# A change to a kernel

A Trainium2 kernel in raw Bass. Each change is traced through the code before it is run; then its result is given, and at the end why.

## The inputs

From the reference program:

~~~python
kernel_name = 'mk_adaln_d1_jaxref_r2_8bb737'
~~~

The reference program's inputs, by name, type and shape:

~~~text
L0_attn_x: float32 [8, 1024, 512]
L0_attn_time_decay: float32 [512]
L0_attn_time_first: float32 [512]
L0_attn_time_mix_key: float32 [1, 1, 512]
L0_attn_time_mix_value: float32 [1, 1, 512]
L0_attn_time_mix_receptance: float32 [1, 1, 512]
L0_attn_Wk: float32 [512, 512]
L0_attn_Wv: float32 [512, 512]
L0_attn_Wr: float32 [512, 512]
L0_attn_Wo: float32 [512, 512]
L0_attn_bo: float32 [512]
L0_ffn_w_gate: float32 [1408, 512]
L0_ffn_w_up: float32 [1408, 512]
L0_ffn_w_down: float32 [512, 1408]
L0_c: float32 [8, 512]
L0_wmod: float32 [512, 3072]
~~~

## The kernel

This version passes the check below. Parts that the changes do not touch are left out, as marked.

~~~python
import numpy as np
import concourse.bass as bass
from concourse import mybir
from contextlib import ExitStack
B, S, H, I = 8, 1024, 512, 1408
P = 128
BLOCK = 16
TILES = B * S // P
SEQ = S // P
KC = H // P
IC = I // P
CH = 2 * P
HALF = I // 2
NB, NBH = H // BLOCK, HALF // BLOCK
PIECE = HALF // 2
MODS = 6
EPS = 1e-5
SX, SW = 16.0, 256.0
SQ = 32.0
TIE = 1.0 + 2.0 ** -21
TINY = 1e-12
C0 = float(round(1.1 * 2 ** 22))
CS_ROOT = float(np.float32(np.sqrt(0.19 * 2 ** 22)))
FIRST, LOOPED = 2, 7
def rwkv_swiglu_kernel(nc, x, time_decay, time_first, share_k, share_v, share_r, wk, wv, wr, wo, bo,
                       w_gate, w_up, w_down, c, wmod, out, mod_dram):
    nc.disable_value_cache = True
    F32, F16, BF16 = mybir.dt.float32, mybir.dt.float16, mybir.dt.bfloat16
    ALU = mybir.AluOpType
    ACT = mybir.ActivationFunctionType
    AX = mybir.AxisListType
# ... lines 32 to 34 left out
    with ctx:
        def sb(name, shape, dt):
            return ctx.enter_context(nc.sbuf_tensor(name, shape, dt))
        def sem(name):
            return ctx.enter_context(nc.semaphore(name))
        w_gu = sb("w_gu", [P, KC, 2, 2, I], F16)
        w_dn = sb("w_dn", [P, 2, IC, H], F16)
        w_pr = sb("w_pr", [P, 4, 2, KC, H], F16)
        tab = sb("tab", [P, 5, H], F32)
        a_mod = sb("a_mod", [P, 2, KC, B], F32)
        a_now = sb("a_now", [P, 3, 2, KC, B], F32)
        a_before = sb("a_before", [P, 3, 2, KC, B], F32)
        mixw = sb("mixw", [P, 3, KC], F32)
        decay = sb("decay", [P, KC], F32)
        bonus = sb("bonus", [P, KC], F32)
        id32 = sb("id32", [P, P], F32)
        id16 = sb("id16", [P, P], F16)
        mhalf = sb("mhalf", [P, 1], F32)
        zcol = sb("zcol", [P, 3 * KC], F32)
        xa = sb("xa", [P, 2, H], F32)
# ... lines 55 to 58 left out
        before = sb("before", [P, 3, KC, P + 1], F32)
        ek = sb("ek", [P, 2, CH], F32)
        ekv = sb("ekv", [P, 2, CH], F32)
        th = sb("th", [P, 2, CH], F32)
# ... lines 63 to 66 left out
        x2 = sb("x2", [P, 4, H], F32)
        st2 = sb("st2", [P, 16], F32)
        hx = sb("hx", [P, H], F32)
        hxl = sb("hxl", [P, 2, H], F16)
# ... lines 71 to 73 left out
        sq = sb("sq", [P, HALF], BF16)
        sqx = sb("sqx", [P, H], BF16)
        nq = sb("nq", [P, HALF], F16)
        sg = sb("sg", [P, 2, PIECE], F32)
        h2 = sb("h2", [P, 2, HALF], F32)
        h2l = sb("h2l", [P, 2, 2, HALF], F16)
        h2T = sb("h2T", [P, 2, IC, P], F16)
        amax = sb("amax", [P, 3, NBH], F32)
        inv = sb("inv", [P, 3, NBH], F32)
        sneg = sb("sneg", [P, 3, NBH], F32)
        shi = sb("shi", [P, 3, NBH], BF16)
        slo = sb("slo", [P, 3, NBH], F16)
        bank = [ctx.enter_context(nc.psum_tensor(f"bank{i}", [P, 512], F32)) for i in range(8)]
# ... lines 87 to 93 stand in the diff
        mod_t, mod_v = sem("mod_t"), sem("mod_v")
        mod_out = sem("mod_out")
        pr_in = [sem(f"pr_in{n}") for n in range(4)]
        pr_t, pr_s, pr_v = sem("pr_t"), sem("pr_s"), sem("pr_v")
# ... lines 98 to 104 stand in the diff
        tab_in = sem("tab_in")
        gb_in = sem("gb_in")
        stored = [sem(f"stored{n}") for n in range(4)]
        ln1_v, ln1_p, ln1_s, ln1_t = (sem(n) for n in ("ln1_v", "ln1_p", "ln1_s", "ln1_t"))
# ... lines 109 to 132 left out
        def reg(eng, value):
            if not isinstance(value, int):
                value = eng.to_reg(value)
                apart(eng)
            return value
        def nth(eng, s, turn, k=None):
# ... lines 139 to 161 left out
        def transpose_h2(s, part):
            rows = h2l[:, :, :, :].rearrange("p a h n -> p a (h n)")
            for n in range(8 * part, min(8 * part + 8, 2 * IC)):
                at, k, a = (n % 8) * P, n // 2, n % 2
                last = nc.tensor.transpose(bank16[1 + part][:, at:at + P], rows[:, a, k * P:(k + 1) * P], id16[:, :])
            last.then_inc(s, 1)
# ... lines 168 to 173 stand in the diff
            if past(later(n, -2)):
                sp.wait_ge(ln1_t, nth(sp, ln1_t, later(n, -2)))
            sp.dma_start(xa[:, n[1] % 2, :], tile_of(xt, n)).then_inc(xa_in[n[1] % 2], 16)
        def ln1_stats(dve, n):
            dve.wait_ge(xa_in[n[1] % 2], came(dve, n, 2))
            if past(later(n, -1)):
                dve.wait_ge(ln1_p, nth(dve, ln1_p, later(n, -1)))
            nc.vector.bn_stats(st1[:, 0:6], xa[:, n[1] % 2, :]).then_inc(ln1_v, 1)
            aggregate(dve, st1, ln1_v, count(ln1_v, n, 1))
        def ln1_factors(pool, n):
            pool.wait_ge(ln1_v, nth(pool, ln1_v, n))
            if past(later(n, -1)):
                pool.wait_ge(ln1_s, nth(pool, ln1_s, later(n, -1)))
            norm_factors(pool, st1, ln1_p, lambda k: count(ln1_p, n, k))
        def ln1_normal(act, n):
            act.wait_ge(ln1_p, nth(act, ln1_p, n))
            nc.scalar.activation(xa[:, n[1] % 2, :], xa[:, n[1] % 2, :], ACT.Identity, scale=st1[:, 9:10],
                                 bias=st1[:, 11:12]).then_inc(ln1_s, 1)
        def ln1_transpose(pe, n):
            pe.wait_ge(ln1_s, nth(pe, ln1_s, n))
            if past(later(n, -1)):
                pe.wait_ge(hT_s, nth(pe, hT_s, later(n, -1)))
            for k in range(KC):
                last = nc.tensor.transpose(ps_t[:, k * P:(k + 1) * P], xa[:, n[1] % 2, k * P:(k + 1) * P], id32[:, :])
            last.then_inc(ln1_t, 1)
        def slot(n):
            return 2 if n[1] % 2 else (n[1] // 2) % 2
        def ln1_last(act, n):
            if past(later(n, -1)):
                act.wait_ge(mix_v, nth(act, mix_v, later(n, -1)))
            if n[1] % SEQ == 0:
                nc.scalar.copy(before[:, :, :, 0:1], zcol[:, :].rearrange("p (m k n) -> p m k n", m=3, n=1)).then_inc(hT_s, 1)
            else:
                act.wait_ge(hT_s, nth(act, hT_s, later(n, -1)))
                nc.scalar.copy(before[:, :, :, 0:1], before[:, :, :, P:P + 1]).then_inc(hT_s, 1)
# ... lines 209 to 215 left out
        def ln1_before(act, n, m):
            act.wait_ge(hT_s, nth(act, hT_s, n, 1))
            ln1_share(act, n, before[:, :, :, 1:P + 1], a_before, m)
        def ln1_now(act, n, m):
            if past(later(n, -1)):
                act.wait_ge(kinl_p, nth(act, kinl_p, later(n, -1), m + 1))
            ln1_share(act, n, now, a_now, m)
# ... lines 223 to 230 left out
        def plain(v):
            return v.rearrange("p (g i j) -> p g i j", j=BLOCK, i=2)
        def plain_scale(v):
            return v.rearrange("p (g i) -> p g i", i=2).unsqueeze(3).to_broadcast([P, v.shape[1] // 2, 2, BLOCK])
        def to_pairs(v):
            return v.rearrange("p (g j i) -> p g i j", j=BLOCK, i=2)
        def paired(v):
            return v.rearrange("p (g j i) -> p g j i", j=BLOCK, i=2)
        def paired_scale(v):
            return v.rearrange("p (g i) -> p g i", i=2).unsqueeze(2).to_broadcast([P, v.shape[1] // 2, BLOCK, 2])
        def quantise(eng, k, src, raw, sq, nb, slot, hi, lo, s, done, tmp=None, grid=None, ready=None, pairs=False, inv_ps=None):
# ... lines 242 to 266 left out
        def square(dst, src):
            return nc.scalar.activation(dst, src, ACT.Square, scale=CS_ROOT)
        def scale_parts(eng, nb, slot, factor, s, done):
            n_, h_, l_ = sneg[:, slot, 0:nb], shi[:, slot, 0:nb], slo[:, slot, 0:nb]
            nc.gpsimd.tensor_scalar(n_, amax[:, slot, 0:nb], -factor / 6.0, -factor * TINY, ALU.mult, ALU.min).then_inc(s, 1)
            eng.wait_ge(s, reg(eng, done(1)))
# ... lines 273 to 281 stand in the diff
        def norm_factors(eng, st, s, done):
            nc.gpsimd.tensor_scalar(st[:, 8:9], st[:, 7:8], EPS, None, ALU.add).then_inc(s, 1)
            eng.wait_ge(s, reg(eng, done(1)))
            nc.gpsimd.tensor_tensor(st[:, 9:10], st[:, 8:9], mhalf[:, :], ALU.pow).then_inc(s, 1)
            eng.wait_ge(s, reg(eng, done(2)))
            nc.gpsimd.tensor_scalar(st[:, 11:12], st[:, 6:7], st[:, 9:10], -1.0, ALU.mult, ALU.mult).then_inc(s, 1)
        stage = mixed[:, :].bitcast(F32)
        wmod_tile = [x2[:, :, :], stage[:, 0:KC * H].rearrange("p (k n) -> p k n", k=KC)]
# ... lines 290 to 361 stand in the diff
                for n, (t, v) in enumerate(((id32, 0.0), (id16, 0.0), (mhalf, -0.5), (zcol, 0.0))):
                    nc.gpsimd.memset(t[:, :], v).then_inc(const_p, 1)
                for n, t in enumerate((id32, id16)):
# ... lines 365 to 452 stand in the diff
                def link(ins):
                    k[0] += 1
                    ins.then_inc(mod_v, 1)
                    dve.wait_ge(mod_v, k[0])
                def modulation(m):
                    to = (0, 1, 2, 4, 3, 5)[m]
                    dve.wait_ge(mod_t, m + 1)
                    row, src = modrow[to], bank[MOD_BANK[m]][0:B, :]
                    if m in (3, 4):
# ... lines 462 to 477 stand in the diff
                                                     mixw[:, m, :].unsqueeze(1).unsqueeze(3).to_broadcast([P, 2, KC, B]), ALU.mult))
# ... lines 479 to 553 stand in the diff
                        last.then_inc(mod_t, 1)
                    if j == MODS:
                        pe.wait_ge(mod_v, ROWS_DONE)
# ... lines 557 to 577 stand in the diff
                def step(g):
                    t, j = g
                    q, n2, n, o = (later(g, k) for k in (6, 2, 1, -1))
# ... lines 581 to 586 stand in the diff
                    if runs(n2) and (j + 2) % SEQ == 0:
                        if past(n):
                            sp.wait_ge(o_v, nth(sp, o_v, n, 1))
                            sp.wait_ge(bias_p, nth(sp, bias_p, n))
# ... lines 591 to 611 left out
                    transposes(1, 5, IC)
                    if runs(n):
                        if runs(g):
                            sp.wait_ge(gu_t, nth(sp, gu_t, g))
# ... lines 616 to 621 stand in the diff
            @block.gpsimd
            def _(pool):
                def low_inputs(n, inputs):
                    at = slot(n) * P
# ... lines 626 to 629 left out
                def step(g):
# ... lines 631 to 643 left out
                    if runs(p3):
                        cp, oc = (p3[1] // 2) % 2, 2 * (p3[1] % 2)
                        pool.wait_ge(rwh_s, nth(pool, rwh_s, p3))
                        nc.gpsimd.tensor_tensor(rw[:, cp, 1, oc:oc + 2, :], th[:, :, :], rw[:, cp, 0, oc:oc + 2, :],
                                                ALU.subtract).then_inc(rwl_p, 1)
                    if runs(q):
# ... lines 650 to 655 stand in the diff
                    if runs(n):
                        pool.wait_ge(xq_v, nth(pool, xq_v, n, 1))
                        scale_parts(pool, NB, 2, SQ, xq_p, lambda k: count(xq_p, n, k))
# ... lines 659 to 689 left out
            def _(act):
# ... lines 691 to 707 left out
                def step(g):
# ... lines 709 to 712 left out
                    if runs(p3):
# ... lines 714 to 717 left out
                        nc.scalar.copy(rw[:, cp, 0, oc:oc + 2, :], th[:, :, :]).then_inc(rwh_s, 1)
                    if runs(g):
# ... lines 720 to 725 stand in the diff
                    if runs(q):
                        ln1_normal(act, q)
# ... lines 728 to 747 left out
                    if runs(n2):
# ... lines 749 to 751 left out
                        nc.scalar.activation(to_pairs(hx[:, :]),
                                             plain(x2[:, n2[1] % 4, :]), ACT.Identity,
                                             scale=st2[:, 9:10], bias=st2[:, 11:12]).then_inc(o_s, 1)
# ... lines 755 to 760 stand in the diff
                def step(g):
                    t, j = g
                    o, n, n2, p4, n5, q = (later(g, k) for k in (-1, 1, 2, 4, 5, 6))
                    attn = ekv[:, :, :].rearrange("p u n -> p (u n)")
# ... lines 765 to 773 left out
                    if runs(o):
# ... lines 775 to 778 left out
                        nc.vector.scalar_tensor_tensor(fin[:, :], ps_o[:, :], 1.0 / (SQ * SW), tab[:, 4, :],
                                                       ALU.mult, ALU.mult).then_inc(fin_v, 1)
                    if runs(g):
                        gated(g, 0)
                    if runs(q):
# ... lines 784 to 789 stand in the diff
                            dve.wait_ge(hT_s, nth(dve, hT_s, n5))
                        dve.wait_ge(h2_v, nth(dve, h2_v, g, 2))
# ... lines 792 to 839 left out
                    if runs(p4):
                        wkv_product(p4)
                        for k in range(2):
# ... lines 843 to 848 stand in the diff
                    dve.wait_ge(sg_s, nth(dve, sg_s, g, i + 1))
                    nc.vector.scalar_tensor_tensor(h2[:, half, at:at + PIECE], bank[2 * (i % 2) + 1][:, 0:PIECE],
                                                   1.0 / (SQ * SW), sg[:, i % 2, :], ALU.mult, ALU.mult).then_inc(h2_v, 1)
# ... lines 852 to 882 left out
            def _(pe):
# ... lines 884 to 904 left out
                def gate_and_up(g, i):
# ... lines 906 to 909 left out
                    for w in range(2):
                        last = products(bank[2 * (i % 2) + w][:, 0:PIECE],
                                        [[xT[:, a, k, :] for a in range(2)] for k in range(KC)],
                                        [[w_gu[:, k, a, w, at:at + PIECE] for a in range(2)] for k in range(KC)])
                    last.then_inc(gu_t, 1)
                def step(g):
                    t, j = g
# ... lines 917 to 922 stand in the diff
                            pe.wait_ge(h2_v, nth(pe, h2_v, later(g, -1)))
                        for i in range(4):
# ... lines 925 to 928 left out
                    if runs(p):
# ... lines 930 to 936 left out
                        for m, dst in enumerate((ps_k, ps_v, ps_r)):
# ... lines 938 to 941 left out
                            for u in range(2):
                                ch = (oc + u) * P
                                last = products(dst[:, u * CH:(u + 1) * CH],
                                                [[w_pr[:, m, a, k, ch:ch + P] for a in range(2)] for k in range(KC)],
                                                [[pair[:, m, a, k] for a in range(2)] for k in range(KC)])
                            last.then_inc(kvr_t, 1)
                    if runs(q):
                        if runs(g):
                            pe.wait_ge(hq_v, nth(pe, hq_v, g, 12))
# ... lines 951 to 956 stand in the diff
                        down(g, 0, 5, 0)
                        down(g, 5, IC, 1)
                def down(g, first, end, part):
# ... lines 960 to 985 left out
    args.append(nc.dram_tensor("mod_dram", (B, 5, H), _mybir.dt.float32, kind="Internal").ap())
# ... lines 987 to 990 left out
~~~

## The check

Each version is built for the chip and then run in the instruction-level simulator with its race detector on. The run must end, and the outputs must be finite and agree with the reference within bounds. A version can fail by a data race, a semaphore race, a deadlock, NaN or inf, wrong values, a read of memory that it has not written, or a refusal by the build. The simulator fills memory that was never written with NaN and refuses most reads of bytes that still belong to an earlier tile. The race detector takes semaphore waits and drains, with what follows from them, as order. Queue order serves between TensorE's matmuls and transposes, except in the row-tile case below; on another engine it does not order a compute instruction's write after an earlier compute instruction's read, whatever the distance. It also counts as data races, when nothing orders them, two engines on one PSUM bank and 32-partition quadrant, reads included; two matmuls from different row tiles of one tiling mode into one bank and quadrant; and two Pool instructions in which different Q7 cores both read or both write the same 16 partitions, the cores being counted from each operand's start partition. A wait on an engine's compute instruction covers its earlier compute instructions. Most reads of SBUF or PSUM bytes last written under another tensor's name are refused, padding included.

## Change 1, to the kernel above

~~~diff
--- before.py
+++ after.py
@@ -87,7 +87,7 @@
         bank16 = [b[:, :].bitcast(F16) for b in bank]
         ps_k, ps_v, ps_r, ps_o, ps_t = bank[4], bank[5], bank[0], bank[6], bank[7]
         ps_inv = [ps_t[:, n * NBH:(n + 1) * NBH] for n in range(3)]
-        small_in = sem("small_in")
+        c_in, small_in = sem("c_in"), sem("small_in")
         wmod_in = [sem(f"wmod_in{n}") for n in range(2)]
         const_p = sem("const_p")
         silu_s = sem("silu_s")
@@ -98,7 +98,8 @@
         wg_in = [sem(f"wg_in{n}") for n in range(4)]
         wg_s, wg_v, wg_p, wg_t = (sem(n) for n in ("wg_s", "wg_v", "wg_p", "wg_t"))
         wg_c = sem("wg_c")
-        wd_in, wd_s, wd_v, wd_p, wd_t = (sem(n) for n in ("wd_in", "wd_s", "wd_v", "wd_p", "wd_t"))
+        wd_in = [sem(f"wd_in{n}") for n in range(2)]
+        wd_s, wd_v, wd_p, wd_t = (sem(n) for n in ("wd_s", "wd_v", "wd_p", "wd_t"))
         wd_c = sem("wd_c")
         xa_in = [sem(f"xa_in{n}") for n in range(2)]
         xr_in = [sem(f"xr_in{n}") for n in range(4)]
@@ -168,6 +169,8 @@
         def runs(turn):
             t, j = turn
             return not isinstance(t, int) or 0 <= j < TILES
+        def fills(turn):
+            return -5 <= turn[1] < KC - 5
         def later(turn, n):
             return turn[0], turn[1] + n
         def ln1_load(sp, n):
@@ -273,9 +276,31 @@
             nc.gpsimd.tensor_copy(h_, n_).then_inc(s, 1)
             eng.wait_ge(s, reg(eng, done(2)))
             nc.gpsimd.tensor_tensor(l_, n_, h_, ALU.subtract).then_inc(s, 1)
-        def times_scale(grid, nb, slot, hi, lo, s):
-            for part, scale in ((hi, shi), (lo, slo)):
-                nc.gpsimd.tensor_tensor(to_pairs(part), plain(grid), plain_scale(scale[:, slot, 0:nb]), ALU.mult).then_inc(s, 1)
+        def flat(v):
+            return v[:, :, :].rearrange("p a n -> p (a n)")
+        amax_w, inv_w, sneg_w, shi_w, slo_w = (flat(v) for v in (amax, inv, sneg, shi, slo))
+        def round_row(k, raw, row, r, a, sq, grid, s):
+            if k == 1:
+                ins = nc.vector.tensor_reduce(a, raw.rearrange("p (g j) -> p g j", j=BLOCK), AX.X, ALU.max,
+                                              apply_absolute_value=True)
+            elif k == 2:
+                ins = nc.vector.tensor_scalar(r, a, TIE / 6.0, TINY, ALU.mult, ALU.max)
+            elif k == 3:
+                ins = nc.vector.reciprocal(r, r)
+            elif k == 4:
+                ins = nc.vector.tensor_tensor(to_pairs(row), plain(raw), plain_scale(r), ALU.mult)
+            elif k == 5:
+                ins = nc.vector.scalar_tensor_tensor(row, sq, C0, row, ALU.add, ALU.add)
+            else:
+                ins = nc.vector.scalar_tensor_tensor(grid, sq, C0, row, ALU.add, ALU.subtract)
+            ins.then_inc(s, 1)
+        def row_scales(eng, blocks, s, done):
+            n_, h_, l_ = sneg_w[:, blocks], shi_w[:, blocks], slo_w[:, blocks]
+            nc.gpsimd.tensor_scalar(n_, amax_w[:, blocks], -SW / 6.0, -SW * TINY, ALU.mult, ALU.min).then_inc(s, 1)
+            eng.wait_ge(s, done(1))
+            nc.gpsimd.tensor_copy(h_, n_).then_inc(s, 1)
+            eng.wait_ge(s, done(2))
+            nc.gpsimd.tensor_tensor(l_, n_, h_, ALU.subtract).then_inc(s, 1)
         def aggregate(eng, st, s, value):
             eng.wait_ge(s, reg(eng, value))
             nc.vector.bn_aggr(st[:, 6:8], st[:, 0:6]).then_inc(s, 1)
@@ -290,72 +315,94 @@
         modrow = [num[0:B, :, :].rearrange("b u n -> b (u n)")[:, 0:H], den[0:B, :, :].rearrange("b u n -> b (u n)")[:, 0:H]]
         mod_last = rw[0:B, :, :, :, :].rearrange("b c a k n -> b (c a k n)").bitcast(F32).rearrange("b (m n) -> b m n", m=4)
         modrow += [mod_last[:, m, :] for m in range(4)]
-        clamp = h2T[0:B, :, :, :].rearrange("b a k c -> b (a k c)").bitcast(F32)[:, 0:2 * H].rearrange("b (m n) -> b m n", m=2)
+        clamp = [ek[0:B, :, :].rearrange("b u n -> b (u n)"), ekv[0:B, :, :].rearrange("b u n -> b (u n)")]
         cT = now[:, 0, :, 0:B]
-        gu_src = [xa[:, 0, :], xa[:, 1, :], ek[:, :, :].rearrange("p u n -> p (u n)"), ekv[:, :, :].rearrange("p u n -> p (u n)")]
-        x2_flat = x2[:, :, :].rearrange("p a n -> p (a n)")
-        gu_tmp, gu_grid = th[:, :, :].rearrange("p u n -> p (u n)"), hxl[:, 0, :]
-        dn_tmp = x2_flat[:, 0:HALF]
-        dn_grid, dn_sq = (x2_flat[:, n * H:(n + 1) * H].bitcast(t)[:, 0:HALF] for n, t in ((2, F16), (3, BF16)))
-        SMALL = 6 + KC
+        NBW = 2 * NB
+        gu_src = [tab[:, 2 * n:2 * n + 2, :] for n in range(2)]
+        gu_row = flat(h2)[:, 0:2 * H]
+        gu_grid = flat(hxl)
+        gu_parts = [h2l[:, a, :, :].rearrange("p h n -> p (h n)")[:, 0:2 * H] for a in range(2)]
+        gu_sq = [bank[2][:, :], bank[6][:, :]]
+        gu_inv = bank[3][:, 0:NBW]
+        def gu_blocks(j):
+            return slice(NBW * (j % 2), NBW * (j % 2) + NBW)
+        x2_flat = flat(x2)
+        down_src = [h2T[:, :, :, :].rearrange("p a k c -> p (a k c)").bitcast(F32), x2_flat[:, H:H + I]]
+        down_row = flat(h2)
+        down_parts = [h2l[:, a, :, :].rearrange("p h n -> p (h n)") for a in range(2)]
+        down_grid = down_parts[1]
+        down_sq = flat(sg).bitcast(BF16)
+        DOWN = slice(0, 2 * NBH)
+        MOD_BANK, AT_BANK = (0, 1, 0, 1, 0, 1), 7
+        PR_BANK = (0, 1, 0, 1)
+        SMALL = 6
         ROWS_DONE, MOD_DONE = 6, 15
-        MOD_BANK = (0, 1, 2, 3, 6, 7)
-        UNROLLED = MODS + 1
-        def each_prep(eng, step):
-            for j in range(UNROLLED):
-                step((0, j))
-            with eng.Fori(0, (IC - UNROLLED) // 2) as t:
-                for j in (UNROLLED, UNROLLED + 1):
-                    step((t, j))
-        def number(g):
-            return g[0] * 2 + g[1]
-        def mixer_row(g):
-            return g[0] * 2 + (g[1] - UNROLLED) if g[1] >= UNROLLED else None
-        def wg_done(g, m, k):
-            return g[0] * 24 + (g[1] * 12 + (2 * (k - 1) + m + 1))
-        def wd_done(r, m, k):
-            return r * 16 + (2 * (k - 1) + m + 1)
-        def pool_done(r, m, k):
-            return r * 10 + (3 * m + k if k < 4 else 6 + 2 * m + (k - 3))
+        MIXED = MODS + 1
+        def each_row(step):
+            for j in range(IC):
+                step(j)
+        def mixer_row(j):
+            return j - MIXED if j >= MIXED else None
+        def wg_done(j, k, m=1):
+            if k == 1:
+                return max(8 * j - 3, 1)
+            if k < 5:
+                return 8 * j + k
+            return 8 * j + 2 * (k - 5) + (m + 6 if j < IC - 1 else m + 5)
+        def pool_done(j, k):
+            return 5 * j + k
+        def wd_done(r, k):
+            return 8 * r + k
         def row_tile(w, r):
-            rows = slice(r * P, (r + 1) * P) if isinstance(r, int) else bass.ds(r * P, P)
-            return w[rows, :]
+            return w[r * P:(r + 1) * P, :]
         def gu_cols(m, half, r):
-            cols = w_gu[:, :, :, m, slice(r * P, r * P + P) if isinstance(r, int) else bass.ds(r * P, P)]
+            cols = w_gu[:, :, :, m, r * P:(r + 1) * P]
             return cols.rearrange("p k a (g j i) -> p (k a) i g j", j=BLOCK, i=2)[:, :, half]
         def gu_psum(m, half):
             return bank16[4 + m][:, :].rearrange("p (t g i j) -> p t i g j", t=2 * KC, j=BLOCK, i=2)[:, :, half]
+        def chan(v):
+            return v.rearrange("(k p) -> p k", p=P)
+        def down_load(sp, r):
+            sp.dma_start(down_src[r % 2], row_tile(w_down, r)).then_inc(wd_in[r % 2], 16)
         with nc.Block() as block:
             @block.sync
             def _(sp):
-                def step(g):
-                    t, j = g
+                def step(j):
                     for m, w in enumerate((w_gate, w_up)):
                         if j >= 2:
-                            sp.wait_ge(wg_v, reg(sp, wg_done((t, j - 2), m, 4)))
-                        sp.dma_start(gu_src[2 * (j % 2) + m], row_tile(w, number(g))).then_inc(wg_in[2 * (j % 2) + m], 16)
+                            sp.wait_ge(wg_v, wg_done(j - 2, 4))
+                        sp.dma_start(gu_src[j % 2][:, m, :], row_tile(w, j)).then_inc(wg_in[2 * (j % 2) + m], 16)
                     if j < MODS:
                         if j >= 2:
                             sp.wait_ge(mod_t, j - 1)
                         sp.dma_start(wmod_tile[j % 2], wmod.rearrange("(k p) n -> p k n", p=P)[:, :, j * H:(j + 1) * H]
                                      ).then_inc(wmod_in[j % 2], 16)
-                    r = mixer_row(g)
-                    if r is None:
-                        if j == UNROLLED - 1:
-                            sp.wait_ge(mod_t, MODS)
-                        return
-                    for m, w in enumerate((wk, wv, wr, wo)):
-                        sp.dma_start(x2[:, m, :], row_tile(w, r)).then_inc(pr_in[m], 16)
-                    sp.dma_start(stage[:, slice(r * I, r * I + I) if isinstance(r, int) else bass.ds(r * I, I)],
-                                 row_tile(w_down, r)).then_inc(wd_in, 16)
-                    sp.wait_ge(pr_t, reg(sp, r * 4 + 4))
-                each_prep(sp, step)
-                sp.wait_ge(wg_v, wg_done((0, IC - 1), 1, 4))
-                for n in range(2):
-                    ln1_load(sp, (0, n))
-                sp.wait_ge(mod_v, MOD_DONE)
-                sp.dma_start(mod_dram[:, 0, :], hx[0:B, :]).then_inc(mod_out, 16)
-                sp.dma_start(mod_dram[:, 1:5, :], mod_last).then_inc(mod_out, 16)
+                    if j == 1:
+                        sp.dma_start(decay[:, :], chan(time_decay), allow_slow_non_contiguous=True).then_inc(small_in, 16)
+                        sp.dma_start(bonus[:, :], chan(time_first), allow_slow_non_contiguous=True).then_inc(small_in, 16)
+                        sp.dma_start(hx[:, :], bo.rearrange("(a h) -> a h", a=1).to_broadcast([P, H])).then_inc(small_in, 16)
+                        for n, m in enumerate((share_k, share_v, share_r)):
+                            sp.dma_start(mixw[:, n, :], chan(m.rearrange("a b h -> (a b h)")), allow_slow_non_contiguous=True
+                                         ).then_inc(small_in, 16)
+                        for n in range(2):
+                            ln1_load(sp, (0, n))
+                    if j == MIXED - 1:
+                        sp.wait_ge(mod_t, MODS)
+                    r = mixer_row(j)
+                    if r is not None:
+                        if r > 0:
+                            sp.wait_ge(pr_t, r * 4)
+                        for m, w in enumerate((wk, wv, wr, wo)):
+                            sp.dma_start(x2[:, m, :], row_tile(w, r)).then_inc(pr_in[m], 16)
+                    if r == 0:
+                        down_load(sp, 0)
+                    if r == 1:
+                        sp.wait_ge(mod_v, MOD_DONE)
+                        sp.dma_start(mod_dram[:, 0, :], hx[0:B, :]).then_inc(mod_out, 16)
+                        sp.dma_start(mod_dram[:, 1:5, :], mod_last).then_inc(mod_out, 16)
+                each_row(step)
+                sp.wait_ge(pr_t, KC * 4)
+                down_load(sp, 1)
                 sp.wait_ge(mod_out, 32)
             @block.gpsimd
             def _(pool):
@@ -365,88 +412,66 @@
                     pool.wait_ge(const_p, n + 1)
                     nc.gpsimd.affine_select(out=t[:, :], in_=t[:, :], compare_op=ALU.not_equal, fill=1.0, base=0,
                                             pattern=[[-1, P]], channel_multiplier=1).then_inc(const_p, 1)
-                def step(g):
-                    for m in range(2):
-                        pool.wait_ge(wg_v, reg(pool, wg_done(g, m, 1)))
-                        scale_parts(pool, NB, m, SW, wg_p, lambda k: pool_done(number(g), m, k))
-                    for m in range(2):
-                        pool.wait_ge(wg_v, reg(pool, wg_done(g, m, 6)))
-                        if g[1] > 0:
-                            pool.wait_ge(wg_t, reg(pool, number(g) * 2 + (m - 1)))
-                        pool.wait_ge(wg_p, reg(pool, pool_done(number(g), m, 3)))
-                        times_scale((nq[:, 0:H], gu_grid)[m], NB, m, h2l[:, 0, m, 0:H], h2l[:, 1, m, 0:H], wg_p)
-                each_prep(pool, step)
-                def down_scales(first, end):
-                    with pool.Fori(first, end) as r:
-                        for m in range(2):
-                            pool.wait_ge(wd_v, reg(pool, wd_done(r, m, 1)))
-                            scale_parts(pool, NBH, m, SW, wd_p, lambda k: r * 6 + (3 * m + k))
-                down_scales(0, KC // 2)
-                ln1_factors(pool, (0, 0))
-                down_scales(KC // 2, KC)
+                def step(j):
+                    pool.wait_ge(wg_v, wg_done(j, 1))
+                    row_scales(pool, gu_blocks(j), wg_p, lambda k: pool_done(j, k))
+                    if j == 4:
+                        ln1_factors(pool, (0, 0))
+                    pool.wait_ge(wg_v, wg_done(j, 6))
+                    if j > 0:
+                        pool.wait_ge(wg_t, 2 * j)
+                    pool.wait_ge(wg_p, pool_done(j, 3))
+                    for part, scale in zip(gu_parts, (shi_w, slo_w)):
+                        nc.gpsimd.tensor_tensor(paired(part), paired(gu_grid), paired_scale(scale[:, gu_blocks(j)]), ALU.mult
+                                                ).then_inc(wg_p, 1)
+                each_row(step)
             @block.scalar
             def _(act):
-                def chan(v):
-                    return v.rearrange("(k p) -> p k", p=P)
                 for k in range(KC):
                     act.dma_start(cT[:, k, :], c.rearrange("b (k p) -> k p b", p=P)[k], allow_slow_non_contiguous=True
-                                  ).then_inc(small_in, 16)
-                act.dma_start(decay[:, :], chan(time_decay), allow_slow_non_contiguous=True).then_inc(small_in, 16)
-                act.dma_start(bonus[:, :], chan(time_first), allow_slow_non_contiguous=True).then_inc(small_in, 16)
-                act.dma_start(hx[:, :], bo.rearrange("(a h) -> a h", a=1).to_broadcast([P, H])).then_inc(small_in, 16)
-                for n, m in enumerate((share_k, share_v, share_r)):
-                    act.dma_start(mixw[:, n, :], chan(m.rearrange("a b h -> (a b h)")), allow_slow_non_contiguous=True
-                                  ).then_inc(small_in, 16)
-                def small_functions():
-                    act.wait_ge(small_in, 16 * SMALL)
-                    nc.scalar.activation(cT, cT, ACT.Silu).then_inc(silu_s, 1)
-                    nc.scalar.activation(decay[:, :], decay[:, :], ACT.Exp).then_inc(silu_s, 1)
-                    nc.scalar.activation(bonus[:, :], bonus[:, :], ACT.Exp).then_inc(silu_s, 1)
-                    act.wait_ge(silu_s, 2)
-                    nc.scalar.activation(decay[:, :], decay[:, :], ACT.Exp, scale=-1.0).then_inc(silu_s, 1)
-                def columns(g):
+                                  ).then_inc(c_in, 16)
+                def columns(j):
                     for m in range(2):
-                        act.wait_ge(wg_t, number(g) * 2 + (m + 1))
+                        act.wait_ge(wg_t, 2 * j + (m + 1))
                         for half in range(2):
-                            nc.scalar.copy(gu_cols(m, half, number(g)), gu_psum(m, half)).then_inc(wg_c, 1)
-                def step(g):
-                    t, j = g
+                            nc.scalar.copy(gu_cols(m, half, j), gu_psum(m, half)).then_inc(wg_c, 1)
+                def step(j):
+                    act.wait_ge(wg_v, wg_done(j, 4))
                     for m in range(2):
-                        act.wait_ge(wg_v, wg_done(g, m, 4))
-                        square((sq, sqx)[m][:, 0:H], h2[:, m, 0:H]).then_inc(wg_s, 1)
+                        square(gu_sq[m], gu_row[:, m * H:(m + 1) * H]).then_inc(wg_s, 1)
                     if j == 0:
-                        small_functions()
-                    r = mixer_row(g)
+                        act.wait_ge(c_in, 16 * KC)
+                        nc.scalar.activation(cT, cT, ACT.Silu).then_inc(silu_s, 1)
+                    if j == 3:
+                        act.wait_ge(small_in, 16 * SMALL)
+                        nc.scalar.activation(decay[:, :], decay[:, :], ACT.Exp).then_inc(silu_s, 1)
+                        nc.scalar.activation(bonus[:, :], bonus[:, :], ACT.Exp).then_inc(silu_s, 1)
+                        act.wait_ge(silu_s, 2)
+                        nc.scalar.activation(decay[:, :], decay[:, :], ACT.Exp, scale=-1.0).then_inc(silu_s, 1)
+                    if j == 5:
+                        ln1_normal(act, (0, 0))
+                    r = mixer_row(j)
                     if r is not None:
                         for m in range(4):
                             act.wait_ge(pr_t, r * 4 + (m + 1))
-                            nc.scalar.activation(w_pr[:, m, 0, :, bass.ds(r * P, P)],
-                                                 bank[m][:, :].rearrange("p (k n) -> p k n", k=KC), ACT.Copy, scale=SW
+                            nc.scalar.activation(w_pr[:, m, 0, :, r * P:(r + 1) * P],
+                                                 bank[PR_BANK[m]][:, :].rearrange("p (k n) -> p k n", k=KC), ACT.Copy, scale=SW
                                                  ).then_inc(pr_s, 1)
                     if j > 0:
-                        columns((t, j - 1))
-                each_prep(act, step)
-                columns((0, IC - 1))
-                def down_columns(first, end):
-                    with act.Fori(first, end) as r:
-                        for m in range(2):
-                            act.wait_ge(wd_v, wd_done(r, m, 4))
-                            square((sq[:, :], dn_sq)[m], h2[:, m, :]).then_inc(wd_s, 1)
-                        for n in range(3):
-                            act.wait_ge(wd_t, r * 3 + (n + 1))
-                            a, z = 4 * n, min(4 * n + 4, IC)
-                            nc.scalar.copy(w_dn[:, :, a:z, bass.ds(r * P, P)].rearrange("p a i n -> p i a n"),
-                                           bank16[1 + n][:, 0:2 * (z - a) * P].rearrange("p (i a n) -> p i a n", a=2, n=P)
-                                           ).then_inc(wd_c, 1)
-                down_columns(0, KC // 2)
-                ln1_normal(act, (0, 0))
-                down_columns(KC // 2, KC)
-                act.wait_ge(mod_v, MOD_DONE + 5)
-                ln1_last(act, (0, 0))
-                for m in range(3):
-                    ln1_before(act, (0, 0), m)
-                for m in range(3):
-                    ln1_now(act, (0, 0), m)
+                        columns(j - 1)
+                    if r == 1:
+                        act.wait_ge(mod_v, MOD_DONE + 5)
+                        ln1_last(act, (0, 0))
+                        ln1_before(act, (0, 0), 0)
+                        ln1_before(act, (0, 0), 1)
+                    if r == 2:
+                        ln1_before(act, (0, 0), 2)
+                        ln1_now(act, (0, 0), 0)
+                    if r == 3:
+                        ln1_now(act, (0, 0), 1)
+                        ln1_now(act, (0, 0), 2)
+                each_row(step)
+                columns(IC - 1)
             @block.vector
             def _(dve):
                 k = [0]
@@ -462,16 +487,17 @@
                         row, src = to_pairs(row), plain(src)
                     link(nc.vector.tensor_scalar(row, src, 1.0 if m in (1, 4) else 0.0, None, ALU.add))
                 def modulation_ends():
+                    dve.wait_ge(small_in, 16 * SMALL)
                     for m in (2, 5):
                         g = modrow[m]
-                        link(nc.vector.scalar_tensor_tensor(clamp[:, 0], g, -1.0, g, ALU.mult, ALU.max))
-                        link(nc.vector.tensor_scalar(clamp[:, 0], clamp[:, 0], 0.25, None, ALU.max))
-                        link(nc.vector.tensor_scalar(clamp[:, 1], g, 0.0, 2.0, ALU.is_ge, ALU.mult))
-                        link(nc.vector.scalar_tensor_tensor(g, clamp[:, 1], -1.0, clamp[:, 0], ALU.add, ALU.mult))
+                        link(nc.vector.scalar_tensor_tensor(clamp[0], g, -1.0, g, ALU.mult, ALU.max))
+                        link(nc.vector.tensor_scalar(clamp[0], clamp[0], 0.25, None, ALU.max))
+                        link(nc.vector.tensor_scalar(clamp[1], g, 0.0, 2.0, ALU.is_ge, ALU.mult))
+                        link(nc.vector.scalar_tensor_tensor(g, clamp[1], -1.0, clamp[0], ALU.add, ALU.mult))
                     link(nc.vector.tensor_tensor(hx[0:B, :], hx[0:B, :], modrow[2], ALU.mult))
                     assert k[0] == MOD_DONE
                     dve.wait_ge(mod_t, MODS + 1)
-                    link(nc.vector.tensor_scalar(a_mod[:, :, :, :], bank[6][:, 0:2 * KC * B].rearrange("p (m k b) -> p m k b", m=2, k=KC),
+                    link(nc.vector.tensor_scalar(a_mod[:, :, :, :], bank[AT_BANK][:, 0:2 * KC * B].rearrange("p (m k b) -> p m k b", m=2, k=KC),
                                                  SX, None, ALU.mult))
                     for m in range(3):
                         link(nc.vector.tensor_tensor(a_now[:, m], a_mod[:, :, :, :],
@@ -479,75 +505,77 @@
                     link(nc.vector.tensor_tensor(a_before[:, :, :, :, :].rearrange("p m a k b -> p m (a k b)"),
                                                  a_mod[:, :, :, :].rearrange("p a k b -> p (a k b)").unsqueeze(1).to_broadcast([P, 3, 2 * KC * B]),
                                                  a_now[:, :, :, :, :].rearrange("p m a k b -> p m (a k b)"), ALU.subtract))
-                def step(g):
-                    t, j = g
-                    for k in range(1, 7):
+                def quantise_row(j, k):
+                    raw, blocks = gu_src[j % 2].rearrange("p m n -> p (m n)"), gu_blocks(j)
+                    if k == 1:
                         for m in range(2):
-                            if k == 1:
-                                dve.wait_ge(wg_in[2 * (j % 2) + m], t * 16 + (j // 2 + 1) * 16)
-                            if k == 5:
-                                dve.wait_ge(wg_s, number(g) * 2 + (m + 1))
-                            if k == 6:
-                                dve.wait_ge(wg_p, pool_done(number(g), m, 1))
-                            quantise(dve, k, h2[:, m, 0:H], gu_src[2 * (j % 2) + m],
-                                     (sq, sqx)[m], NB, m, None, None, wg_v, lambda k: wg_done(g, m, k),
-                                     *((None, None) if m == 0 else (gu_tmp, gu_grid)))
-                    if j == 1:
-                        dve.wait_ge(small_in, 16 * SMALL)
+                            dve.wait_ge(wg_in[2 * (j % 2) + m], 16 * (j // 2 + 1))
+                    if k in (2, 3, 4):
+                        dve.wait_ge(wg_v, wg_done(j, k - 1))
+                    if k < 5:
+                        round_row(k, raw, gu_row, gu_inv, amax_w[:, blocks], None, None, wg_v)
+                        return
+                    if k == 6 and j > 0:
+                        dve.wait_ge(wg_p, pool_done(j - 1, 5))
+                    for m in range(2):
+                        half = slice(m * H, (m + 1) * H)
+                        if k == 5:
+                            dve.wait_ge(wg_s, 2 * j + m + 1)
+                        else:
+                            dve.wait_ge(wg_v, wg_done(j, 5, m))
+                        round_row(k, None, gu_row[:, half], None, None, gu_sq[m], gu_grid[:, half], wg_v)
+                def step(j):
+                    if j == 0:
+                        quantise_row(0, 1)
+                    for k in (2, 3, 4):
+                        quantise_row(j, k)
+                    if j < IC - 1:
+                        quantise_row(j + 1, 1)
+                    for k in (5, 6):
+                        quantise_row(j, k)
+                    if j == 4:
+                        ln1_stats(dve, (0, 0))
                     if 1 <= j <= MODS:
                         modulation(j - 1)
                     if j == MODS:
                         modulation_ends()
-                    r = mixer_row(g)
+                    r = mixer_row(j)
                     if r is not None:
                         for m in range(4):
                             dve.wait_ge(pr_s, r * 4 + (m + 1))
                             nc.vector.scalar_tensor_tensor(
-                                w_pr[:, m, 1, :, bass.ds(r * P, P)], bank[m][:, :].rearrange("p (k n) -> p k n", k=KC), SW,
-                                w_pr[:, m, 0, :, bass.ds(r * P, P)], ALU.mult, ALU.subtract).then_inc(pr_v, 1)
-                each_prep(dve, step)
-                dve.wait_ge(wd_in, 16 * KC)
-                def quantise_down(first, end):
-                    with dve.Fori(first, end) as r:
-                        for k in range(1, 9):
-                            for m in range(2):
-                                if k == 5:
-                                    dve.wait_ge(wd_s, r * 2 + (m + 1))
-                                quantise(dve, k, h2[:, m, :], stage[:, bass.ds(r * I + m * HALF, HALF)],
-                                         (sq, dn_sq)[m], NBH, m, h2l[:, 0, m, :], h2l[:, 1, m, :], wd_v,
-                                         lambda k: wd_done(r, m, k), *((None, None) if m == 0 else (dn_tmp, dn_grid)),
-                                         lambda: dve.wait_ge(wd_p, r * 6 + (3 * m + 3)))
-                quantise_down(0, KC // 2)
-                ln1_stats(dve, (0, 0))
-                quantise_down(KC // 2, KC)
+                                w_pr[:, m, 1, :, r * P:(r + 1) * P], bank[PR_BANK[m]][:, :].rearrange("p (k n) -> p k n", k=KC), SW,
+                                w_pr[:, m, 0, :, r * P:(r + 1) * P], ALU.mult, ALU.subtract).then_inc(pr_v, 1)
+                each_row(step)
             @block.tensor
             def _(pe):
-                def transpose_gu(g):
-                    t, j = g
+                def transpose_gu(j):
+                    pe.wait_ge(wg_p, pool_done(j, 5))
                     for m in range(2):
-                        pe.wait_ge(wg_p, pool_done(number(g), m, 5))
                         if j > 0:
-                            pe.wait_ge(wg_c, t * 8 + (4 * j - 2 + 2 * m))
+                            pe.wait_ge(wg_c, 4 * j - 2 + 2 * m)
                         for k in range(KC):
                             for a in range(2):
-                                at = (2 * k + a) * P
-                                last = nc.tensor.transpose(bank16[4 + m][:, at:at + P], h2l[:, a, m, k * P:(k + 1) * P],
-                                                           id16[:, :])
+                                at, ch = (2 * k + a) * P, m * H + k * P
+                                last = nc.tensor.transpose(bank16[4 + m][:, at:at + P], gu_parts[a][:, ch:ch + P], id16[:, :])
                         last.then_inc(wg_t, 1)
-                def step(g):
-                    t, j = g
-                    r = mixer_row(g)
+                def step(j):
+                    r = mixer_row(j)
                     if r is not None:
                         for m in range(4):
+                            if 4 * r + m >= 2:
+                                pe.wait_ge(pr_v, 4 * r + m - 1)
                             pe.wait_ge(pr_in[m], r * 16 + 16)
                             for k in range(KC):
-                                last = nc.tensor.transpose(bank[m][:, k * P:(k + 1) * P], x2[:, m, k * P:(k + 1) * P], id32[:, :])
+                                last = nc.tensor.transpose(bank[PR_BANK[m]][:, k * P:(k + 1) * P], x2[:, m, k * P:(k + 1) * P], id32[:, :])
                             last.then_inc(pr_t, 1)
                     if j > 0:
-                        transpose_gu((t, j - 1))
+                        transpose_gu(j - 1)
                     if j < MODS:
                         pe.wait_ge(silu_s, 1)
                         pe.wait_ge(wmod_in[j % 2], 16 * (j // 2 + 1))
+                        if j >= 2:
+                            pe.wait_ge(mod_v, j - 1)
                         for k in range(KC):
                             last = nc.tensor.matmul(bank[MOD_BANK[j]][0:B, :], cT[:, k, :], wmod_tile[j % 2][:, k, :],
                                                     start=(k == 0), stop=(k == KC - 1))
@@ -557,21 +585,14 @@
                         for n, m in enumerate((1, 0)):
                             for k in range(KC):
                                 at = (n * KC + k) * B
-                                last = nc.tensor.transpose(bank[6][:, at:at + B], modrow[m][:, k * P:(k + 1) * P], id32[0:B, 0:B])
+                                last = nc.tensor.transpose(bank[AT_BANK][:, at:at + B], modrow[m][:, k * P:(k + 1) * P], id32[0:B, 0:B])
                         last.then_inc(mod_t, 1)
-                    if r is not None:
-                        pe.wait_ge(pr_v, r * 4 + 4)
+                    if r == 1:
+                        pe.wait_ge(mod_v, MOD_DONE + 1)
+                        ln1_transpose(pe, (0, 0))
                 pe.wait_ge(const_p, 6)
-                each_prep(pe, step)
-                transpose_gu((0, IC - 1))
-                def transpose_down(first, end):
-                    with pe.Fori(first, end) as r:
-                        pe.wait_ge(wd_v, wd_done(r, 1, 8))
-                        for part in range(3):
-                            transpose_h2(wd_t, part)
-                transpose_down(0, KC // 2)
-                ln1_transpose(pe, (0, 0))
-                transpose_down(KC // 2, KC)
+                each_row(step)
+                transpose_gu(IC - 1)
         with nc.Block() as block:
             @block.sync
             def _(sp):
@@ -581,6 +602,8 @@
                     if runs(q) and q[1] > 1:
                         ln1_load(sp, q)
                     if runs(n2):
+                        if j == -1:
+                            sp.wait_ge(wd_v, wd_done(3, 4))
                         if past(later(n2, -4)):
                             sp.wait_ge(stored[n2[1] % 4], came(sp, later(n2, -4), 4))
                         sp.dma_start(x2[:, n2[1] % 4, :], tile_of(xt, n2)).then_inc(xr_in[n2[1] % 4], 16)
@@ -616,6 +639,10 @@
                         sp.wait_ge(xq_v, nth(sp, xq_v, n))
                         sp.dma_start_transpose(xT[:, :, :, :].rearrange("p a k n -> p (a k) n"),
                                                hxl[:, :, :].rearrange("p a n -> p (a n)")).then_inc(xt_in, 16)
+                    if j in (-5, -4):
+                        r = j + 5
+                        sp.wait_ge(wd_v, wd_done(r, 4))
+                        down_load(sp, r + 2)
                 each_step(sp, step)
                 for s in stored:
                     sp.wait_ge(s, 16 * TILES // len(stored))
@@ -650,6 +677,10 @@
                         ln1_factors(pool, q)
                     if runs(later(g, 5)):
                         low_inputs(later(g, 5), (0, 1, 2))
+                    if fills(g):
+                        r = j + 5
+                        pool.wait_ge(wd_v, wd_done(r, 1))
+                        row_scales(pool, DOWN, wd_p, lambda k: 3 * r + k)
                     if runs(g):
                         pool.wait_ge(hq_v, nth(pool, hq_v, g, 1))
                         scale_parts(pool, NBH, 0, SQ, hq_p, lambda k: count(hq_p, g, k))
@@ -720,6 +751,9 @@
                         silu(g, 1)
                     if runs(n5):
                         high_inputs(n5, (0, 1, 2))
+                    if fills(g):
+                        act.wait_ge(wd_v, wd_done(j + 5, 4))
+                        square(down_sq, down_row).then_inc(wd_s, 1)
                     if runs(g):
                         silu(g, 2)
                         square_half(g, 0)
@@ -755,6 +789,14 @@
                     if runs(q):
                         for m in range(3):
                             ln1_now(act, q, m)
+                    if fills(g):
+                        r = j + 5
+                        for n in range(3):
+                            act.wait_ge(wd_t, r * 3 + (n + 1))
+                            a, z = 4 * n, min(4 * n + 4, IC)
+                            nc.scalar.copy(w_dn[:, :, a:z, r * P:(r + 1) * P].rearrange("p a i n -> p i a n"),
+                                           bank16[1 + n][:, 0:2 * (z - a) * P].rearrange("p (i a n) -> p i a n", a=2, n=P)
+                                           ).then_inc(wd_c, 1)
                 each_step(act, step)
             @block.vector
             def _(dve):
@@ -784,6 +826,8 @@
                         ln1_stats(dve, q)
                     if runs(n5):
                         mix(n5)
+                    if fills(g):
+                        quantise_down(j + 5)
                     if runs(g):
                         gated(g, 1)
                         if runs(n5):
@@ -843,6 +887,25 @@
                             for u in range(2):
                                 wkv_scan(p4, k, u)
                         wkv_quotient(p4)
+                def quantise_down(r):
+                    dve.wait_ge(wd_in[r % 2], 16 * (r // 2 + 1))
+                    for k in range(1, 9):
+                        if k in (2, 3, 4, 6, 7):
+                            dve.wait_ge(wd_v, wd_done(r, k - 1))
+                        if k == 5:
+                            dve.wait_ge(wd_s, r + 1)
+                        if k == 6 and r > 0:
+                            dve.wait_ge(wd_t, 3 * r)
+                        if k == 7:
+                            dve.wait_ge(wd_p, 3 * r + 3)
+                        if k == 8:
+                            dve.wait_ge(wd_v, wd_done(r, 7))
+                        if k < 7:
+                            round_row(k, down_src[r % 2], down_row, inv_w[:, DOWN], amax_w[:, DOWN], down_sq, down_grid, wd_v)
+                        else:
+                            scale = (shi_w, slo_w)[k - 7]
+                            nc.vector.tensor_tensor(paired(down_parts[k - 7]), paired(down_grid), paired_scale(scale[:, DOWN]), ALU.mult
+                                                    ).then_inc(wd_v, 1)
                 def gated(g, i):
                     half, at = i // 2, (i % 2) * PIECE
                     dve.wait_ge(gu_t, nth(dve, gu_t, g, i + 1))
@@ -917,6 +980,8 @@
                     n, q = later(g, 2), later(g, 6)
                     if runs(g):
                         pe.wait_ge(xt_in, nth(pe, xt_in, g))
+                        if j == 0:
+                            pe.wait_ge(wd_c, 3 * KC)
                         if runs(later(g, 3)):
                             pe.wait_ge(exp_s, nth(pe, exp_s, later(g, 3)))
                         if past(later(g, -1)):
@@ -951,6 +1016,13 @@
                         if runs(later(g, 1)):
                             pe.wait_ge(xq_v, nth(pe, xq_v, later(g, 1), 4))
                         ln1_transpose(pe, q)
+                    if fills(g):
+                        r = j + 5
+                        pe.wait_ge(wd_v, wd_done(r, 8))
+                        if r > 0:
+                            pe.wait_ge(wd_c, 3 * r)
+                        for part in range(3):
+                            transpose_h2(wd_t, part)
                     if runs(g):
                         if runs(n):
                             pe.wait_ge(o_v, nth(pe, o_v, n, 1))
~~~

### Trace

1. Hunks in order.
 - Semaphores: `c_in` is added, `wd_in` becomes two, and `fills(turn)` is true for j = -5..-2.
 - Helpers: `times_scale` goes; `flat`, `round_row` and `row_scales` come, with flat views of `amax`, `inv`, `sneg`, `shi`, `slo`.
 - Buffers: gate/up rows load into `tab`, are worked in `h2`, have squares in banks 2 and 6, inverses in bank 3, grid in `hxl`, parts in `h2l`. Down rows use `h2T` and `x2`.
 - Banks: `MOD_BANK` and `PR_BANK` use 0 and 1, `AT_BANK` is 7.
 - First block: every engine unrolls `IC` = 11 rows. SP issues the small loads, Pool runs `row_scales`, Vector issues row j+1's first reduction inside step j.
 - Second block: the four down rows are quantised at j = -5..-2, with waits on `wd_v`, `wd_s`, `wd_p`, `wd_t`, `wd_c`.

2. Does `wg_done` match the increments? Row 0: k1=1, k2..k4=2..4, row 1's k1=5, k5=6,7, k6=8,9. Row 1: 10, 11, 12, row 2's k1=13, then 14..17. The formula gives `wg_done(1, 1)` = 5, `wg_done(0, 5, m)` = 6+m, `wg_done(0, 6)` = 9. Row 10 has no next k1: k4=84, k5=85,86, and the formula gives 85+m. The numbers agree. Pool makes 3+2 increments of `wg_p` per row, which agrees with `5 * j + k`.

3. Are the PSUM operands legal? k=2 and k=3 write bank 3 as fp32. k=4 takes `raw` from SBUF and the inverse from PSUM; k=5 and k=6 take one PSUM square and one SBUF row. The Trainium skill's PSUM page permits one PSUM tensor input for VectorE. Pool touches `amax`, `sneg`, `shi`, `slo`, `hxl` and `h2l`, all in SBUF, so its ban from PSUM is respected.

4. Banks 2, 3 and 6: Scalar's squares of row j wait for `wg_done(j, 4)`, beyond row j-1's k6 on Vector; Vector's k5 waits for `wg_s`. Bank 3 belongs to Vector alone in this block. Modulation j=2 reuses bank 0 after `pe.wait_ge(mod_v, j - 1)` = 1, the read of modulation 0. The first `PR_BANK` writes at j=7 follow `pe.wait_ge(mod_v, ROWS_DONE)`. These are ordered.

5. Could overwriting `tab` by row j hit a live read? SP waits for `wg_done(j - 2, 4)`; the last read of the raw row is k=4, and k=1 precedes it on Vector. Closed by that wait.

6. `hxl` as grid: k=6 of row j waits for `pool_done(j - 1, 5)`, after Pool's two products of row j-1. Pool's `h2l` writes wait for `wg_t` 2j, the transposes of row j-1. Both ordered.

7. `amax`: `gu_blocks(j)` gives columns 0..63 for even rows and 64..127 for odd rows. Vector writes them in k=1; Pool reads them in `nc.gpsimd.tensor_scalar(n_, amax_w[:, blocks], ...)`, the first operation of `row_scales`. The question is what holds row 2's k=1 behind Pool's read for row 0.
 - Vector's order: step 0 issues k1(0), k2..k4(0), k1(1), k5(0), k6(0). Step 1 issues k2..k4(1), then `quantise_row(j + 1, 1)`, which is k1(2), writing columns 0..63.
 - `wg_p` is waited on only at `if k == 6 and j > 0`. At step 0 j is 0, so nothing; at step 1 it comes after k1(2).
 - The removed loop had `if k == 6: dve.wait_ge(wg_p, pool_done(number(g), m, 1))`, precisely the wait for Pool's `amax` read. It has no replacement at that place.

8. Is there an indirect edge? Vector's waits up to k1(2) are `wg_in`, `wg_v` and `wg_s`.
 - `wg_in` for row 2 comes from SP after `wg_v` 4, Vector's own count. SP's earlier steps 0 and 1 wait on nothing that Pool rows raise; the j=1 extras are loads.
 - `wg_s` 1 and 2 come from Scalar step 0, which has waited only for `wg_v` 4. `columns(0)`, which would carry Pool through `wg_t`, is in Scalar step 1.
 - Modulation's `mod_t` wait comes after k1(2) in step 1.
 Pool's read waits for `wg_v` 1 and raises `wg_p` to 1; nothing that Vector has waited for includes it.

9. Is it only the first pair? Step 2 issues k1(3) into columns 64..127, last read by Pool for row 1 with increment 6. Vector's latest `wg_p` wait, in step 1's k6, is `pool_done(0, 5)` = 5. One short. Modulation 0 in step 1 waits for `mod_t` 1, PE step 0, which precedes any `transpose_gu`. For step 7, k1(8) needs Pool row 6 (increment 31), while k6(6) waited for 30; step 6's `mod_t` 7 only carries `transpose_gu(5)`. The gap recurs. In the last row no k1 is issued.

10. Down rows: `amax_w[:, DOWN]` is safe, since k=7 of row r waits for `wd_p` 3r+3 before the next k=1. `down_grid` at k=6 waits for `wd_t` 3r. Sizes: `h2T` holds 2816 F16, that is 1408 F32; `sg` as BF16 holds 1408; both equal `I`. Row 3 lies in `x2` slots 1 to 3; x tile 1 loads into slot 1 at j=-1 after `wd_done(3, 4)`. PE at j=0 waits for `wd_c` 12. No fault there.

11. Squares of gate/up rows are now fp32 rather than BF16. Base plus value still rounds to the same step except within a few units of a binade edge, so values should hold. The middle of `ln1_share` and `quantise` is left out and plays no part.

12. Ranking: the write of `amax` by Vector's early reduction against Pool's unretired read of the same columns lacks order on every schedule, from row 2 on. Pool would probably have read in time, so values might survive, but between Vector and Pool the detector takes only semaphore waits and drains, with what follows from them, as order. Nothing found would stop the build or the run earlier. The forecast is a data race on `amax`.

Verdict before the run: it fails with a data race (chance of passing: 5 in 100).

### Result

The version failed with a data race.

~~~text
RaceCondition: Single-core race (core 0)
WRITE(amax) without proper synchronization with prior op READ(amax) which is Pool instruction #12, but this WRITE is only synchronized with Pool instructions through #4.
Prior Instruction I-152 :  PL TensorScalarPtr wait:S[wg_v]>=1 out=[dt.float32@sneg_set:[[132, 128], [1, 64]]] in=[dt.float32@amax_set:[[132, 128], [1, 64]], -42.666666666666664, -0.000000000256] op0=AluOpType.mult reverse0=False op1=AluOpType.min reverse1=False apply_transpose=False is_tensor_scalar_addr=False is_scalar_tensor_tensor=False is_tensor_tensor_scan=False negate_second_output=False  update:S[wg_p]++1
Current Instruction I-488 : DVE TensorReduce wait:S[wg_in1]>=32 out=[dt.float32@amax_set:[[132, 128], [1, 64]]] in=[dt.float32@tab_set:[[2560, 128], [16, 64], [1, 16]]] op=AluOpType.max axis=AxisListType.X apply_absolute_value=True  update:S[wg_v]++1
~~~

## Trying a fix

Steps 7 to 9 found this. I-488, waiting for `wg_in1` at 32, is row 2's reduction; I-152, waiting for `wg_v` at 1, is Pool's `amax` read for row 0. The reduction of row j needs `pool_done(j - 2, 1)` in every row from 2 on.

~~~diff
--- before.py
+++ after.py
@@ -511,4 +511,6 @@
                         for m in range(2):
                             dve.wait_ge(wg_in[2 * (j % 2) + m], 16 * (j // 2 + 1))
+                        if j > 1:
+                            dve.wait_ge(wg_p, pool_done(j - 2, 1))
                     if k in (2, 3, 4):
                         dve.wait_ge(wg_v, wg_done(j, k - 1))
~~~

Each early reduction now follows Pool's read of the same 64 columns, whichever step issues it. No cycle arises: Pool's read for row j-2 needs only its finished reduction and Pool's earlier rows, whose transposes and `ln1_stats` come from earlier steps. Counts are unchanged, since no increment is added. The remaining risk is a fault the first race hid, most likely around the down rows in the second block, where many lines are left out. Chance of passing: 80 in 100.

The patched version passed the check.

The pass confirms that waiting for Pool's read of row j-2 cures the fault; the patched version was not run on a chip. The wait adds no more order than the reuse needs, and the early reduction stays inside the previous row's step. Its cost is that this reduction can be held when Pool is late. By the counts, the wait before k=6 could instead become `pool_done(j, 1)`, for j = 0 as well; that form was not run.

## Why change 1 failed

The deciding rule is that engines are ordered only by semaphores; the Trainium skill's architecture page calls unsynced concurrent access to the same memory a real hazard. Before the change, `dve.wait_ge(wg_p, pool_done(number(g), m, 1))` stood before k=6, ahead of the next row's k=1, and so protected `amax`. A chip would be exposed to wrong scales if Pool ran late.

The trace in hindsight. The forecast was right. Step 7 decided it, and step 8 closed the indirect paths through `wg_in` and `wg_s`. Step 9's recount holds: row 1's read is increment 6 against a wait for 5, and row 6's is 31 against 30.

Step 10's size of `h2T` recounts too: shape [P, 2, IC, P] gives 2 · 11 · 128 = 2816 F16, or 1408 F32.

Step 11 rested on a guess about rounding; the patched version settles that the values hold under the check. It also settles that the down rows in step 10 raise no fault there.

To carry over. When a write is moved ahead over a reused buffer, check that semaphore waits, directly or through another engine, still order the other engine's last read of those bytes before it. With two slots, as here, that is the read of the row two back, and a wait later in the same step does not serve.
